# A change to a kernel

A Trainium2 kernel in raw Bass. Each change is traced through the code before it is run; then its result is given, and at the end why.

## The inputs

From the reference program:

~~~python
kernel_name = 'mk_gnn_resnorm_d2_gnn_r8_679d80'
~~~

The reference program's inputs, by name, type and shape:

~~~text
x: float32 [12500, 64]
src: int32 [400000]
dst: int32 [400000]
L0_gnn_W1: float32 [128, 128]
L0_gnn_b1: float32 [128]
L0_gnn_W2: float32 [128, 64]
L0_gnn_b2: float32 [64]
L1_gnn_W1: float32 [64, 64]
L1_gnn_b1: float32 [64]
L1_gnn_W2: float32 [64, 64]
L1_gnn_b2: float32 [64]
~~~

## The kernel

This version passes the check below. Parts that the changes do not touch are left out, as marked.

~~~python
import concourse.bass as bass
from concourse import mybir
from contextlib import ExitStack
P = 128
N_NODES, CH, HID = 12500, 64, 128
N_EDGES = 400000
NBLK = -(-N_NODES // P)
LAST = N_NODES - (NBLK - 1) * P
NC = NBLK * CH
LOGW = 12
W = 1 << LOGW
SORTED = P * W
NODE_BITS = 14
LOW = (1 << NODE_BITS) - 1
REAL = 0x20000000
PAD = 0x30000000
TILES = 16
NCH = -(-N_EDGES // (P * TILES))
NCH += NCH % 2
NT = NCH * TILES
HALF = TILES // 2
GROUPS = TILES // 4
CREDIT = 8
# ... lines 24 to 26 left out
DB = 256
NDB = NBLK * P // DB
# ... lines 29 to 33 left out
SRC_GROUP = 14
PARTS = [9, 9] + [8] * 10
SPLIT = 2048.0
# ... lines 37 to 42 stand in the diff
    ctx = ExitStack()
    with ctx:
        def sb(name, shape, dt):
            return ctx.enter_context(nc.sbuf_tensor(name, shape, dt))
        def sem(name):
            return ctx.enter_context(nc.semaphore(name))
        def dram(name, shape, dt):
            return nc.dram_tensor(name, shape, dt, kind="Internal").ap()
        d_a = dram("table_a", (NBLK * P, HID), f32)
        d_b = dram("table_b", (NBLK * P, HID), f32)
        d_h = dram("table_h", (NBLK * P, CH), f32)
        d_keys = dram("sorted_keys", (SORTED // CH, CH), f32)
        d_sub = dram("sub_heads", (P, CH), f32)
# ... lines 56 to 61 stand in the diff
        X = sb("X", [P, NC], f32)
        NE = N_EDGES // P
        EX = sb("EX", [P, NC], f32)
        HP = sb("HP", [P, NC], f32)
        arena = sb("arena", [P, 2 * W], f32)
        keyb = [arena[:, 0:W], arena[:, W:2 * W]]
        TMP = arena[:, 0:NC]
# ... lines 69 to 80 stand in the diff
        at += BCOLS * P // 2
        one_s = U[:, at:at + 7 * P].bitcast(bf16).rearrange("p (j u n) -> p j u n", j=7, u=2)
        at += 7 * P
        one_d = U[:, at:at + 7 * DB].bitcast(bf16).rearrange("p (j u n) -> p j u n", j=7, u=2)
        assert at + 7 * DB <= 15872
        CT = max(PARTS) * SB * DB // 4
        ct = [U[:, k * CT:(k + 1) * CT].bitcast(mybir.dt.float8e4) for k in range(3)]
# ... lines 88 to 93 stand in the diff
        stage = room[:, 0:PPI * P]
        stageT = room[:, PPI * P:2 * PPI * P]
        sums = room[:, 0:2 * PPI * P]
        R = sb("R", [P, 2, 512], f32)
        S = sb("S", [CH, 2, 512], f32)
        stg = sb("stg", [P, 2, 2 * TILES], i32)
        ident = sb("ident", [P, P], f32)
# ... lines 101 to 104 left out
        w2s = sb("w2s", [HID, CH], f32)
        b1r = sb("b1r", [1, 4 * P], f32)
        ones1 = sb("ones1", [1, P], f32)
        b2b = sb("b2b", [P, CH], f32)
        w_cv = sb("w_cv", [P, 3 * P], f32)
# ... lines 110 to 115 stand in the diff
        qi = sb("qi", [P, NBLK], i32)
        q = qi[:, :].bitcast(f32)
# ... lines 118 to 133 left out
        deg = sb("deg", [P, NBLK], f32)
# ... lines 135 to 138 left out
        iota_i = sb("iota_i", [P, DB], i32)
        iota_r = sb("iota_r", [P, DB], bf16)
        ones_b = sb("ones_b", [P, 1], bf16)
        ones_c = sb("ones_c", [P, 1], f32)
        zrow = sb("zrow", [1, P], bf16)
# ... lines 144 to 149 stand in the diff
        one1 = sb("one1", [1, 1], f32)
        expo = sb("expo", [P, 1], i32)
# ... lines 152 to 155 left out
        ps = ctx.enter_context(nc.psum_tensor("ps", [P, 8, 512], f32))
# ... lines 157 to 164 left out
        keys_out, back_in, masks_out = sem("keys_stored"), sem("heads_loaded"), sem("masks_stored")
        rows1_chosen, rows2_chosen, counts_ready, shifted = (sem(n) for n in (
            "sub_head_rows_chosen", "key_rows_chosen", "counts_ready", "counts_shifted"))
        g_sub, g_key, order_done = sem("sub_heads_gathered"), sem("key_rows_gathered"), sem("order_done")
        gath = [[sem(f"message_rows_gathered_{k}_{h}") for h in range(2)] for k in range(2)]
        gath_cv = [[sem(f"feature_rows_gathered_{k}_{h}") for h in range(2)] for k in range(2)]
        staged_idx = sem("indices_staged")
        t_ready, relu_done, m_ready, scan_done, o_ready, out_copied, out_free = (sem(n) for n in (
            "messages_summed", "relu_done", "columns_ready", "scanned", "rows_turned", "rows_copied", "rows_stored"))
        msk_in = [sem("mask_loaded_0"), sem("mask_loaded_1")]
        outd = [sem("rows_out_0"), sem("rows_out_1")]
        h_staged = sem("conv_nodes_staged")
        g_end, h_ready, h_out = sem("ends_gathered"), sem("features_ready"), sem("features_stored")
        var_ready, deg_ready, rooted = sem("variance_ready"), sem("degree_ready"), sem("rooted")
        shifted_down, exped, sum_ready, logged, out_ready = (sem(n) for n in (
# ... lines 180 to 185 stand in the diff
        cols_made = sem("bucket_numbers_made")
        hot_ready, count_ready, count_copied, count_free = (sem(n) for n in (
            "one_hots_ready", "counts_summed", "counts_copied", "counts_stored"))
        c_out = [sem(f"counts_out_{g}") for g in range(7)]
        deg_summed, degrees_done = sem("degrees_summed"), sem("degrees_done")
        top_ready, top_row, top_one, top_all = (sem(n) for n in (
# ... lines 192 to 196 left out
        passed = {e.engine: sem(f"passed_{n}") for n, e in (("sp", nc.sync), ("pool", nc.gpsimd), ("pe", nc.tensor), ("act", nc.scalar))}
# ... lines 198 to 206 left out
        KEY_BUF = len(plan) % 2
        NTURN = len(turn_from)
        TURNS = [0, NTURN + 1, 2 * NTURN + 1]
# ... lines 210 to 215 stand in the diff
                eng.wait_ge(signal, value)
            eng.sem_inc(passed[eng.engine], 1)
        block = ctx.enter_context(nc.Block())
        @block.sync
        def _(sp):
# ... lines 221 to 246 left out
            def sort_io(k):
# ... lines 248 to 253 left out
                sp.dma_start(headb[:], d_head.rearrange("p o -> (p o)").partition_broadcast(P)).then_inc(back_in, 16)
                if k == 1:
                    later = d_keys.rearrange("a b -> (a b)")[MOST_SAME:MOST_SAME + (P - 1) * W]
                    sp.dma_start(keyb[1 - KEY_BUF][0:P - 1, :], later.rearrange("(p w) -> p w", w=W)).then_inc(back_in, 16)
                else:
                    sp.dma_start(prevk[1:P, :], d_last[0:P - 1, :]).then_inc(back_in, 16)
# ... lines 260 to 282 stand in the diff
                    sp.dma_start(msk[k], cols.partition_broadcast(CH)).then_inc(msk_in[k], 16)
                load(0, 0)
                load(1, 1)
                rows = d_rows.rearrange("(c p k) d -> c p (k d)", p=P, k=TILES)
                with sp.Fori(0, NCH // 2, 1) as i:
                    for k in range(2):
                        c = i * 2 + k
                        g = (chunks_before + c) * GROUPS
                        sp.wait_ge(scan_done, g + (CREDIT + GROUPS))
                        load(c + 2, k)
                        if k == 1:
                            sp.wait_ge(outd[0], (chunks_before + c + 1) * 8)
                            sp.sem_inc(out_free, 1)
                        sp.wait_ge(out_copied, g + (CREDIT + GROUPS))
                        sp.dma_start(rows[bass.ds(c, 1)].rearrange("o p n -> (o p) n"), outr[:, k, :]).then_inc(outd[k], 16)
                    sp.wait_ge(outd[1], (i * 2 + (chunks_before + 2)) * 8)
                    sp.sem_inc(out_free, 1)
                landed = (chunks_before + NCH) * 8 + (chunks_before + NCH) // NCH * 16
                if isinstance(landed, int):
                    sp.wait_ge(msk_in[0], landed)
                    sp.wait_ge(msk_in[1], landed)
# ... lines 304 to 312 stand in the diff
                sort_io(2)
                with sp.Fori(0, 3, 1) as r:
                    sp.wait_ge(h_ready, r + 1)
                    sp.dma_start(d_h.rearrange("(c p) d -> p c d", p=P),
                                 HP[:, :].rearrange("p (c d) -> p c d", d=CH)).then_inc(h_out, 16)
# ... lines 318 to 331 left out
        def _(pool):
# ... lines 333 to 346 left out
            def gather(dst, table, index, signal):
                nc.gpsimd.indirect_dma_start(dst, None, table, bass.IndirectOffsetOnAxis(ap=index, axis=0)).then_inc(signal, 16)
# ... lines 349 to 369 left out
            def pass_gather(chunks_before, lots, width, per):
                with pool.Fori(0, NCH // 2, 1) as i:
                    for k in range(2):
                        c = i * 2 + k
                        used = t_ready if lots == 2 else m_ready
                        pool.wait_ge(used, (chunks_before + c) * GROUPS + (CREDIT - GROUPS))
                        for n in range(lots):
                            lst = (idx_lo[:, bass.ds(c * TILES, TILES)], idx_hi[:, bass.ds(c * TILES, TILES)])[n] \
                                if lots == 2 else idx_lo[:, bass.ds(c * TILES, TILES)]
                            nc.gpsimd.tensor_copy(stg[:, k, n * TILES:(n + 1) * TILES], lst).then_inc(staged_idx, 1)
                        hold(pool, (staged_idx, c * lots + (lots if lots == 2 else per)))
                        for t in range(TILES):
                            for n in range(lots):
                                at = (k * lots + n) * TILES * width + t * width
                                gather(arena[:, at:at + width], ((d_b, d_a)[n] if lots == 2 else d_h),
                                       stg[:, k, n * TILES + t:n * TILES + t + 1],
                                       (gath if lots == 2 else gath_cv)[k][t // HALF])
            def ends(passes):
                stored_rows = passes * NCH + CREDIT
                if isinstance(stored_rows, int):
                    pool.wait_ge(out_free, stored_rows)
                else:
                    hold(pool, (out_free, stored_rows))
# ... lines 393 to 402 stand in the diff
                with pool.Fori(0, 3, 1) as r:
                    hold(pool, (h_out, r * 16 + 16))
                    pass_gather((r + 1) * NCH, 1, CH, r * NCH + (2 * NCH + 1))
                    ends(r + 2)
            with pool.Else():
                pool.wait_ge(flag_ready, 1)
        @block.scalar
        def _(act):
# ... lines 411 to 420 left out
            def odd_banks(k):
                for n in range(NTURN + (k != 1)):
                    for b in range(1, 8, 2):
                        act.wait_ge(turned, 8 * (TURNS[k] + n) + b + 1)
                        if n < NTURN:
                            dst_cols = keyb[1 - turn_from[n]][:, b * 512:(b + 1) * 512]
                            nc.scalar.copy(dst_cols, ps[:, b, :]).then_inc(odd_copied, 1)
                        else:
                            dst_cols = by_tile[:, :, 4 * b:4 * b + 4]
                            nc.scalar.copy(dst_cols, ps[:, b, :].rearrange("p (j q) -> p q j", j=4)).then_inc(odd_copied, 1)
            odd_banks(0)
            odd_banks(1)
            for h in range(2):
# ... lines 434 to 474 stand in the diff
                nc.scalar.activation(dinv[:], e_deg[:], ACT.Sqrt).then_inc(rooted, 1)
                with act.Fori(0, 3, 1) as r:
                    copy_turned(r)
# ... lines 478 to 484 stand in the diff
                with act.Fori(0, 3, 1) as r:
                    copy_turned(r)
                    with act.Fori(0, NDB // SB, 1) as n:
                        act.wait_ge(acc_ready, r * SB + n + 1)
                        nc.scalar.copy(sums, psf[:, 0:SB * DB]).then_inc(acc_copied, 1)
            act.wait_ge(shifted_down, 1)
            nc.scalar.activation(TMP, EX[:], ACT.Exp).then_inc(exped, 1)
# ... lines 492 to 501 left out
        def _(pe):
# ... lines 503 to 519 left out
            def turns(k):
                for n in range(NTURN + (k != 1)):
                    pe.wait_ge(turn_in, TURNS[k] + n + 1)
                    from_buf = keyb[turn_from[n] if n < NTURN else KEY_BUF]
                    for b in range(8):
                        for j in range(4):
                            f = 4 * b + j
                            last = nc.tensor.transpose(ps[:, b, j * P:(j + 1) * P], from_buf[:, f * P:(f + 1) * P], ident[:])
# ... lines 528 to 534 left out
            pe.wait_ge(flag_in, 1)
            nc.tensor.matmul(ps[0:1, 1, 0:1], fl[:, 2:3], ones_c[:], start=True, stop=True).then_inc(flag_in, 1)
            for h in range(2):
                pe.wait_ge(b_shifted, h + 1)
                if h:
                    pe.wait_ge(b_copied, h)
# ... lines 541 to 599 stand in the diff
                    pe.wait_ge(h_staged, r * STEPS + k + 1)
                    for j in range(PPI):
                        last = nc.tensor.transpose(psf[:, j * P:(j + 1) * P], stage[:, j * P:(j + 1) * P], ident[:])
                    last.then_inc(t_turned, 1)
                    pe.wait_ge(t_evac, r * STEPS + k + (STEPS + 1))
                    for j in range(PPI):
# ... lines 606 to 613 stand in the diff
                with pe.Fori(0, 3, 1) as r:
                    project(r)
                    with pe.Fori(0, NCH // 2, 1) as i:
                        for k in range(2):
                            c = i * 2 + k
                            for g in range(GROUPS + 1):
                                if g in (0, GROUPS // 2):
                                    pe.wait_ge(gath_cv[k][g * 2 // GROUPS], (r * (NCH // 2) + i) * (16 * HALF) + 16 * HALF)
                                if g < GROUPS:
                                    G = ((r + 1) * NCH + c) * GROUPS + g
                                    hold(pe, (scan_done, G + (CREDIT - 1)))
                                    for t in range(4):
                                        a = k * TILES * CH + (4 * g + t) * CH
                                        last = nc.tensor.transpose(ps[0:CH, 2 + g % 2, t * P:(t + 1) * P],
# ... lines 628 to 634 stand in the diff
                with pe.Fori(0, 3, 1) as r:
                    project(r)
                    pe.wait_ge(top_ready, r + 1)
                    nc.tensor.transpose(ps[0:1, 4, 0:P], top[:], ident[:]).then_inc(top_row, 1)
                    pe.wait_ge(top_one, r + 1)
                    nc.tensor.matmul(ps[:, 4, 0:1], ones1[:], one1[:], start=True, stop=True).then_inc(top_all, 1)
# ... lines 641 to 664 left out
        def _(dve):
# ... lines 666 to 680 left out
            nc.vector.memset(low_cv[:, 1:2], 0.0)
            dve.wait_ge(made, 9)
# ... lines 683 to 688 stand in the diff
            nc.vector.tensor_scalar(sgn[:, 0:SIGNS - 1], bit[:, 0:SIGNS - 1], -2.0, 1.0, ALU.mult, ALU.add)
            dve.drain()
# ... lines 691 to 693 left out
            for h in range(2):
                hs = slice(h * CH, (h + 1) * CH)
                nc.vector.tensor_copy(w_ab[hs, (2 + h) * P:(3 + h) * P], w1b[hs, :])
                last = nc.vector.tensor_tensor(w_ab[hs, h * P:(h + 1) * P], w_ab[hs, h * P:(h + 1) * P], w1b[hs, :],
# ... lines 698 to 740 left out
            def network(k):
                turn = 0
                for n, (kind, L, d) in enumerate(plan):
# ... lines 744 to 749 left out
                    else:
                        last = network_step(kind, L, d, keyb[n % 2], keyb[(n + 1) % 2])
                        if n + 1 < len(plan) and plan[n + 1][0] == "turn":
                            last.then_inc(turn_in, 1)
                    dve.drain()
                nc.vector.tensor_copy(subh[:], keyb[KEY_BUF].rearrange("p (a b) -> p a b", b=CH)[:, :, 0]).then_inc(heads_ready, 1)
            def segments(k):
                ks, kf = keyb[KEY_BUF], kb_i[1 - KEY_BUF]
                nc.vector.tensor_scalar(kf, kb_i[KEY_BUF], NODE_BITS, None, ALU.logical_shift_right)
# ... lines 759 to 767 stand in the diff
                    nc.vector.tensor_copy(by_tile[:, :, 4 * b:4 * b + 4], ps[:, b, :].rearrange("p (j q) -> p q j", j=4))
                dve.wait_ge(odd_copied, 4 * (TURNS[k] + NTURN + 1))
# ... lines 770 to 772 left out
            def search(k, queries, op):
# ... lines 774 to 777 left out
                rows = HP[:, 0:n * CH].rearrange("p (c d) -> p c d", d=CH)
# ... lines 779 to 805 left out
            def ends(k):
                nc.vector.tensor_scalar(mu[:], cle[:, 1:], -1.0, 0.0, ALU.add, ALU.max)
                dve.drain()
                nc.vector.tensor_copy(e0[:], mu[:])
                dve.drain()
                nc.vector.tensor_scalar(e1[:], e0[:], (SORTED - 1) // (TILES * P) * (TILES * P), None, ALU.bitwise_and)
                nc.vector.tensor_scalar(e2[:], e0[:], P - 1, 4, ALU.bitwise_and, ALU.logical_shift_left)
                nc.vector.tensor_scalar(e3[:], e0[:], 7, TILES - 1, ALU.logical_shift_right, ALU.bitwise_and)
                dve.drain()
                nc.vector.tensor_tensor(e1[:], e1[:], e2[:], ALU.bitwise_or)
                dve.drain()
                nc.vector.tensor_tensor(endr[:], e1[:], e3[:], ALU.bitwise_or)
                dve.wait_ge(shifted, k + 1)
                nc.vector.tensor_tensor(cnt[:], cle[:, 1:], ps[:, 0, 0:NBLK], ALU.subtract)
                dve.drain()
                nc.vector.tensor_scalar(some[:], cnt[:], 0.0, None, ALU.is_gt).then_inc(order_done, 1)
                dve.drain()
# ... lines 823 to 839 left out
            nc.vector.tensor_tensor(mu[:, 0:BCOLS], cle[:, 1:BCOLS + 1], ps[:, 0, 0:BCOLS], ALU.subtract)
            dve.drain()
            nc.vector.tensor_reduce(fl[:, 1:2], mu[:, 0:BCOLS], AX.X, ALU.max)
# ... lines 843 to 849 stand in the diff
            nc.vector.tensor_copy(flag[:], ps[0:1, 1, 0:1]).then_inc(flag_ready, 1)
# ... lines 851 to 854 left out
            nc.vector.tensor_scalar(i2[:, 0:BCOLS], i1[:, 0:BCOLS], 1.0, None, ALU.add).then_inc(starts_ready, 1)
# ... lines 856 to 887 left out
            nc.vector.tensor_scalar(nums, turned_keys, DB - 1, None, ALU.bitwise_and)
            dve.drain()
# ... lines 890 to 921 stand in the diff
                dve.drain()
# ... lines 923 to 930 left out
                nc.vector.tensor_scalar(mu[:], sd[:], 1.0 / CH, EPS, ALU.mult, ALU.add).then_inc(var_ready, 1)
                dve.wait_ge(rooted, n)
                nc.vector.reciprocal(mu[:], sd[:])
# ... lines 934 to 940 stand in the diff
            nc.vector.tensor_tensor(TMP, EX[:], EX[:], ALU.subtract)
            nc.vector.memset(HP[:], 0.0)
# ... lines 943 to 970 left out
            def out_of(r, t, tv, n, inv):
                nc.vector.tensor_tensor(tv, tv, inv, ALU.mult)
                dve.drain()
                nc.vector.tensor_tensor(tv, tv, b_cv[:, bass.ds(r * CH, CH)][:, None, :].to_broadcast([P, n, CH]), ALU.add)
# ... lines 975 to 982 stand in the diff
                network(2)
# ... lines 984 to 1064 left out
~~~

## The check

Each version is built for the chip and then run in the instruction-level simulator with its race detector on. The run must end, and the outputs must be finite and agree with the reference within bounds. A version can fail by a data race, a semaphore race, a deadlock, NaN or inf, wrong values, a read of memory that it has not written, or a refusal by the build. The simulator fills memory that was never written with NaN and refuses most reads of bytes that still belong to an earlier tile.

## Change 1, to the kernel above

~~~diff
--- before.py
+++ after.py
@@ -37,6 +37,7 @@
 PAIRS = NBLK // 2
 PPI = 7
 SIGNS = 8
+WINDOW_END = NBLK * P - P
 def gnn(nc, x, src, dst, w1, b1, w2, b2, cw1, cb1, cw2, cb2, out):
     f32, bf16, i32, f16 = mybir.dt.float32, mybir.dt.bfloat16, mybir.dt.int32, mybir.dt.float16
     ALU, ACT, AX = mybir.AluOpType, mybir.ActivationFunctionType, mybir.AxisListType
@@ -56,6 +57,8 @@
         d_head = dram("heads", (P, 1), f32)
         d_last = dram("last_keys", (P, 1), f32)
         d_keep = dram("keep", (1, SORTED), bf16)
+        d_local = dram("local_sources", (1, SORTED), bf16)
+        d_first = dram("window_firsts", (P, 2), i32)
         d_pen = dram("penalty", (1, SORTED), bf16)
         d_rows = dram("scan_rows", (NT * P, CH), f32)
         d_count = dram("edge_counts", (NDB, P, NBLK * DB // 2), bf16)
@@ -69,12 +72,15 @@
         U = sb("U", [P, 15872], f32)
         idx_lo = U[:, 0:NT].bitcast(i32)
         idx_hi = U[:, NT:2 * NT].bitcast(i32)
+        loc = [U[:, NT + k * TILES * P // 2:NT + (k + 1) * TILES * P // 2].bitcast(bf16) for k in range(2)]
+        one_a = [U[:, NT + TILES * P + k * 512:NT + TILES * P + (k + 1) * 512] for k in range(2)]
         at = 2 * NT
         msk_all = U[:, at:at + TILES * P].bitcast(bf16)
         msk = [msk_all[0:CH, k * TILES * P:(k + 1) * TILES * P] for k in range(2)]
         at += TILES * P
         keep = U[:, at:at + W // 2].bitcast(bf16)
         pen = U[:, at + W // 2:at + W].bitcast(bf16)
+        local = U[:, at + W:at + W + W // 2].bitcast(bf16)
         vS = U[:, at:at + BCOLS * P // 2].bitcast(bf16)
         at += BCOLS * P // 2
         vD = U[:, at:at + BCOLS * P // 2].bitcast(bf16)
@@ -88,6 +94,8 @@
         ct_load = [U[:, k * CT:(k + 1) * CT].bitcast(bf16) for k in range(3)]
         ctile = arena[:, 0:7 * SRC_GROUP * DB // 4].bitcast(mybir.dt.float8e4).rearrange("p (g n) -> p g n", g=7)
         ctile_out = arena[:, 0:7 * SRC_GROUP * DB // 4].bitcast(bf16).rearrange("p (g n) -> p g n", g=7)
+        rows_b = HP[:, 0:2 * TILES * HID].rearrange("p (k t d) -> p k t d", k=2, t=TILES)
+        window = [HP[:, (2 * TILES + k) * HID:(2 * TILES + k + 1) * HID] for k in range(2)]
         parts = arena[:, 0:NC].bitcast(f16).rearrange("p (c n) -> p c n", n=P)
         room = sb("room", [P, 2 * TILES * CH], f32)
         outr = room[:, :].rearrange("p (k n) -> p k n", k=2)
@@ -110,6 +118,7 @@
         b_cv = sb("b_cv", [P, 3 * CH], f32)
         low_cv = sb("low_cv", [P, 3], f32)
         pcol = sb("pcol", [P, 1], i32)
+        pcolf = sb("pcolf", [P, 1], f32)
         bit = sb("bit", [P, SIGNS], i32)
         sgn = sb("sgn", [P, SIGNS], f32)
         flip = sb("flip", [P, SIGNS], f32)
@@ -144,6 +153,9 @@
         orow = sb("orow", [1, 512], bf16)
         join = sb("join", [P, CH], f32)
         fl = sb("fl", [P, 4], f32)
+        win = sb("win", [P, 2], i32)
+        win_top = sb("win_top", [P, 2], i32)
+        firsts = iota_i[0:1, :]
         flag = sb("flag", [1, 1], i32)
         top = sb("top", [P, 1], f32)
         row1 = sb("row1", [1, P], f32)
@@ -180,6 +192,8 @@
             "logits_shifted", "exponentiated", "sum_ready", "logarithm_done", "output_ready"))
         stored = sem("output_stored")
         ex_free = sem("ex_free")
+        firsts_in, one_a_ready = sem("window_firsts_loaded"), sem("one_hot_sources_ready")
+        win_in = [sem("window_loaded_0"), sem("window_loaded_1")]
         flag_in, flag_ready = sem("overflows_found"), sem("path_chosen")
         starts_ready, g_pairs, b_shifted, b_turned, b_copied, b_ready = (sem(n) for n in (
             "bucket_rows_chosen", "bucket_rows_gathered", "buckets_aligned", "buckets_turned", "buckets_copied", "bucket_columns_ready"))
@@ -210,6 +224,12 @@
         QCOLS = [NBLK, BCOLS, NBLK]
         QUERIED = [0, NBLK, NBLK + BCOLS]
         STEPS = PAIRS // PPI
+        FUSED = NCH // NDB
+        PHASES = GROUPS + 2
+        BPAIRS = NBLK // 2
+        def share(c, g):
+            f = c * PHASES + g
+            return range(f * BPAIRS // (FUSED * PHASES), (f + 1) * BPAIRS // (FUSED * PHASES))
         by_tile = keyb[1 - KEY_BUF].rearrange("p (q f) -> p q f", q=P)
         def hold(eng, *waits):
             for signal, value in waits:
@@ -260,23 +280,16 @@
                     sp.wait_ge(masks_ready, k // 2 + 1)
                     rows, t = (d_pen, pen) if k == 0 else (d_keep, keep)
                     sp.dma_start(rows.rearrange("o (p w) -> (o p) w", p=P), t).then_inc(masks_out, 16)
-                    sp.wait_ge(masks_out, k // 2 * 16 + 16)
+                    if k == 0:
+                        sp.dma_start(d_local.rearrange("o (p w) -> (o p) w", p=P), local).then_inc(masks_out, 16)
+                        sp.dma_start(d_first, win[:]).then_inc(masks_out, 16)
+                    sp.wait_ge(masks_out, 48 + k // 2 * 16)
+                    if k == 0:
+                        sp.dma_start(firsts, d_first.rearrange("(o p) k -> o (p k)", o=1)).then_inc(firsts_in, 16)
             sort_io(0)
             sp.wait_ge(order_done, 1)
             load_edges()
             sort_io(1)
-            sp.sem_inc(count_free, CREDIT)
-            with sp.Fori(0, NDB, 1) as d:
-                for g in range(7):
-                    hold(sp, (count_copied, d * 49 + (g * 7 + 7 + CREDIT)))
-                    half = SRC_GROUP * DB // 2
-                    sp.dma_start(d_count[bass.ds(d, 1), :, g * half:(g + 1) * half].rearrange("o p n -> (o p) n"),
-                                 ctile_out[:, g, :]).then_inc(c_out[g], 16)
-                    if g:
-                        sp.wait_ge(c_out[g - 1], d * 16 + 16)
-                        sp.sem_inc(count_free, 1)
-                sp.wait_ge(c_out[6], d * 16 + 16)
-                sp.sem_inc(count_free, 1)
             def pass_io(mask_row, chunks_before):
                 def load(c, k):
                     cols = mask_row[bass.ds(c * (TILES * P), TILES * P)]
@@ -304,9 +317,52 @@
                 else:
                     hold(sp, (msk_in[0], landed), (msk_in[1], landed))
             sp.sem_inc(out_free, CREDIT)
-            pass_io(d_pen[0, :], 0)
+            sp.sem_inc(count_free, CREDIT)
+            sp.wait_ge(firsts_in, 16)
             sp.wait_ge(flag_ready, 1)
+            sp.wait_ge(order_done, 2)
             general = sp.value_load(flag[0:1, 0:1])
+            with sp.If(general > 0):
+                pass_io(d_pen[0, :], 0)
+            with sp.Else():
+                rows = d_rows.rearrange("(c p k) d -> c p (k d)", p=P, k=TILES)
+                def load(c, k):
+                    edges = bass.ds(c * (TILES * P), TILES * P)
+                    first = sp.value_load(firsts[:, bass.ds(c, 1)], min_val=0, max_val=WINDOW_END)
+                    sp.dma_start(msk[k], d_pen[0, edges].partition_broadcast(CH)).then_inc(msk_in[k], 16)
+                    sp.dma_start(loc[k], d_local[0, edges].partition_broadcast(P)).then_inc(win_in[k], 16)
+                    sp.dma_start(window[k], d_a[bass.ds(first, P), :]).then_inc(win_in[k], 16)
+                load(0, 0)
+                load(1, 1)
+                with sp.Fori(0, NDB, 1) as d:
+                    stored_lots = 0
+                    for n in range(FUSED):
+                        c, k = d * FUSED + n, n % 2
+                        g = c * GROUPS
+                        sp.wait_ge(t_ready, g + (CREDIT + GROUPS))
+                        sp.wait_ge(scan_done, g + (CREDIT + GROUPS))
+                        load(c + 2, k)
+                        if n:
+                            sp.wait_ge(outd[1 - k], d * (FUSED * 8) + (n + 1) // 2 * 16)
+                            sp.sem_inc(out_free, 1)
+                        hold(sp, (out_copied, g + (CREDIT + GROUPS)))
+                        sp.dma_start(rows[bass.ds(c, 1)].rearrange("o p n -> (o p) n"), outr[:, k, :]).then_inc(outd[k], 16)
+                        for lot in range(stored_lots, share(n, PHASES - 1).stop // 7):
+                            hold(sp, (count_copied, d * BPAIRS + (lot * 7 + 7 + CREDIT)))
+                            half = SRC_GROUP * DB // 2
+                            sp.dma_start(d_count[bass.ds(d, 1), :, lot * half:(lot + 1) * half].rearrange("o p n -> (o p) n"),
+                                         ctile_out[:, lot, :]).then_inc(c_out[lot], 16)
+                            if lot:
+                                sp.wait_ge(c_out[lot - 1], d * 16 + 16)
+                                sp.sem_inc(count_free, 1)
+                            stored_lots = lot + 1
+                    sp.wait_ge(outd[1], d * (FUSED * 8) + FUSED * 8)
+                    sp.sem_inc(out_free, 1)
+                    sp.wait_ge(c_out[6], d * 16 + 16)
+                    sp.sem_inc(count_free, 1)
+                for k in range(2):
+                    sp.wait_ge(msk_in[k], NCH * 8 + 16)
+                    sp.wait_ge(win_in[k], NCH * 16 + 32)
             with sp.If(general > 0):
                 sp.wait_ge(ex_free, 1)
                 load_edges()
@@ -393,10 +449,20 @@
                 for c in range(NBLK):
                     gather(EX[:, c * CH:(c + 1) * CH], d_rows, endr[:, c:c + 1], g_end)
             pool.wait_ge(order_done, 2)
-            pass_gather(0, 2, HID, 0)
-            ends(1)
             pool.wait_ge(flag_ready, 1)
             general = pool.value_load(flag[0:1, 0:1])
+            with pool.If(general > 0):
+                pass_gather(0, 2, HID, 0)
+            with pool.Else():
+                with pool.Fori(0, NDB, 1) as d:
+                    for n in range(FUSED):
+                        c, k = d * FUSED + n, n % 2
+                        pool.wait_ge(t_ready, c * GROUPS + (CREDIT - GROUPS))
+                        nc.gpsimd.tensor_copy(stg[:, k, 0:TILES], idx_lo[:, bass.ds(c * TILES, TILES)]).then_inc(staged_idx, 1)
+                        hold(pool, (staged_idx, c + 1))
+                        for t in range(TILES):
+                            gather(rows_b[:, k, t, :], d_b, stg[:, k, t:t + 1], gath[k][t // HALF])
+            ends(1)
             with pool.If(general > 0):
                 search_rows(2)
                 pool.wait_ge(order_done, 3)
@@ -434,41 +500,52 @@
                 act.wait_ge(b_turned, h + 1)
                 half = BCOLS // 2 * P
                 nc.scalar.copy(arena[:, h * half:(h + 1) * half], psf[:, 0:half]).then_inc(b_copied, 1)
-            act.wait_ge(b_ready, 1)
-            act.sem_inc(count_copied, CREDIT)
-            with act.Fori(0, NDB, 1) as d:
-                for g in range(7):
-                    act.wait_ge(count_free, d * 7 + (g + 1 + CREDIT - 7))
-                    for j in range(7):
-                        hold(act, (count_ready, d * 49 + (g * 7 + j + 1 + CREDIT)))
-                        nc.scalar.copy(ctile[:, g, j * 512:(j + 1) * 512], ps[:, j, :], saturate=False).then_inc(count_copied, 1)
-            def copy_rows(c, k, g, before):
+            def copy_rows(c, k, g, before, bank):
                 G = (before + c) * GROUPS + g
                 act.wait_ge(o_ready, G + (CREDIT + 1))
                 if g == 0:
                     act.wait_ge(out_free, before + c + (CREDIT - 1))
-                nc.scalar.copy(outr[:, k, g * 4 * CH:(g + 1) * 4 * CH], ps[:, 4 + g % 2, 0:4 * CH]).then_inc(out_copied, 1)
+                nc.scalar.copy(outr[:, k, g * 4 * CH:(g + 1) * 4 * CH], ps[:, bank, 0:4 * CH]).then_inc(out_copied, 1)
             act.sem_inc(relu_done, CREDIT)
             act.sem_inc(out_copied, CREDIT)
-            with act.Fori(0, NCH // 2, 1) as i:
-                for k in range(2):
-                    c = i * 2 + k
-                    for g in range(GROUPS + 2):
-                        if g < GROUPS:
-                            G = c * GROUPS + g
-                            act.wait_ge(t_ready, G + (CREDIT + 1))
-                            act.wait_ge(m_ready, G + (CREDIT - 1))
-                            nc.scalar.activation(R[:, g % 2, :], ps[:, g % 2, :], ACT.Relu).then_inc(relu_done, 1)
-                        if g >= 2:
-                            copy_rows(c, k, g - 2, 0)
+            act.sem_inc(count_copied, CREDIT)
+            def relu(c, g):
+                G = c * GROUPS + g
+                act.wait_ge(t_ready, G + (CREDIT + 1))
+                act.wait_ge(m_ready, G + (CREDIT - 1))
+                nc.scalar.activation(R[:, g % 2, :], ps[:, g % 2, :], ACT.Relu).then_inc(relu_done, 1)
+            act.wait_ge(b_ready, 1)
+            act.wait_ge(flag_ready, 1)
+            general = act.value_load(flag[0:1, 0:1])
+            with act.If(general > 0):
+                with act.Fori(0, NCH // 2, 1) as i:
+                    for k in range(2):
+                        for g in range(PHASES):
+                            if g < GROUPS:
+                                relu(i * 2 + k, g)
+                            if g >= 2:
+                                copy_rows(i * 2 + k, k, g - 2, 0, 4 + g % 2)
+            with act.Else():
+                with act.Fori(0, NDB, 1) as d:
+                    for n in range(FUSED):
+                        c, k = d * FUSED + n, n % 2
+                        for g in range(PHASES):
+                            if g < GROUPS:
+                                relu(c, g)
+                            if g >= 2:
+                                copy_rows(c, k, g - 2, 0, 4)
+                            for m in share(n, g):
+                                if m % 7 == 0:
+                                    act.wait_ge(count_free, d * 7 + (m // 7 + 1 + CREDIT - 7))
+                                hold(act, (count_ready, d * BPAIRS + (m + 1 + CREDIT)))
+                                nc.scalar.copy(ctile[:, m // 7, m % 7 * 512:(m % 7 + 1) * 512], ps[:, 5 + m % 2, :],
+                                               saturate=False).then_inc(count_copied, 1)
             act.wait_ge(var_ready, 1)
             nc.scalar.activation(sd[:], mu[:], ACT.Sqrt).then_inc(rooted, 1)
             def copy_turned(r):
                 with act.Fori(0, STEPS, 1) as k:
                     act.wait_ge(t_turned, r * STEPS + k + (STEPS + 1))
                     nc.scalar.copy(stageT[:], psf[:, 0:PPI * P]).then_inc(t_evac, 1)
-            act.wait_ge(flag_ready, 1)
-            general = act.value_load(flag[0:1, 0:1])
             with act.If(general > 0):
                 odd_banks(2)
                 act.wait_ge(deg_ready, 1)
@@ -478,7 +555,7 @@
                     with act.Fori(0, NCH // 2, 1) as i:
                         for k in range(2):
                             for g in range(GROUPS):
-                                copy_rows(i * 2 + k, k, g, (r + 1) * NCH)
+                                copy_rows(i * 2 + k, k, g, (r + 1) * NCH, 4 + g % 2)
             with act.Else():
                 act.wait_ge(deg_ready, 1)
                 nc.scalar.activation(dinv[:], e_deg[:], ACT.Sqrt).then_inc(rooted, 1)
@@ -541,59 +618,79 @@
                 for c in range(BCOLS // 2):
                     last = nc.tensor.transpose(psf[:, c * P:(c + 1) * P], HP[:, c * 2 * P:c * 2 * P + P], ident[:])
                 last.then_inc(b_turned, 1)
-            pe.wait_ge(b_ready, 1)
-            nc.tensor.matmul(ps[:, 7, 0:NBLK], zrow[:], orow[:, 0:NBLK], start=True, stop=False)
+            pe.wait_ge(order_done, 2)
             pe.sem_inc(count_ready, CREDIT)
-            with pe.Fori(0, NDB, 1) as d:
-                for g in range(7):
-                    for j in range(7):
-                        m = g * 7 + j
-                        pe.wait_ge(hot_ready, d * 49 + (m + 1))
-                        hold(pe, (count_copied, d * 49 + (m + 1 + CREDIT - 7)))
-                        for u in range(2):
-                            for half in range(2):
-                                nc.tensor.matmul(ps[:, 7, bass.ds(d * 2 + half, 1)], one_d[:, j, u, half * P:(half + 1) * P],
-                                                 ones_b[:], start=False, stop=False)
-                            last = nc.tensor.matmul(ps[:, j, u * DB:(u + 1) * DB], one_s[:, j, u, :], one_d[:, j, u, :],
-                                                    start=True, stop=True)
-                        last.then_inc(count_ready, 1)
-            nc.tensor.matmul(ps[:, 7, 0:NBLK], zrow[:], orow[:, 0:NBLK], start=False, stop=True).then_inc(deg_summed, 1)
-            pe.wait_ge(order_done, 2)
             pe.sem_inc(t_ready, CREDIT)
             pe.sem_inc(m_ready, CREDIT)
             pe.sem_inc(o_ready, CREDIT)
-            def sum_messages(c, k, g):
+            def second_product(c, g):
                 G = c * GROUPS + g
-                pe.wait_ge(relu_done, G + (CREDIT - 1))
+                pe.wait_ge(relu_done, G + (CREDIT + 1))
+                pe.wait_ge(scan_done, G + (CREDIT - 1))
+                nc.tensor.matmul(ps[0:CH, 2 + g % 2, :], w2s[:], R[:, g % 2, :], start=True, stop=True).then_inc(m_ready, 1)
+            def rows_back(c, g, before, bank, banks):
+                G = (before + c) * GROUPS + g
+                hold(pe, (scan_done, G + (CREDIT + 1)), (out_copied, G + (CREDIT + 1 - banks)))
                 for t in range(4):
-                    o = ps[:, g % 2, t * P:(t + 1) * P]
-                    for n in range(2):
-                        a = (k * 2 + n) * TILES * HID + (4 * g + t) * HID
-                        last = nc.tensor.matmul(o, arena[:, a:a + HID], ident[:], start=n == 0, stop=n == 1)
-                last.then_inc(t_ready, 1)
-            def rows_back(c, g, before):
-                G = (before + c) * GROUPS + g
-                hold(pe, (scan_done, G + (CREDIT + 1)), (out_copied, G + (CREDIT - 1)))
-                for t in range(4):
-                    last = nc.tensor.transpose(ps[:, 4 + g % 2, t * CH:(t + 1) * CH], S[:, g % 2, t * P:(t + 1) * P],
+                    last = nc.tensor.transpose(ps[:, bank, t * CH:(t + 1) * CH], S[:, g % 2, t * P:(t + 1) * P],
                                                ident[0:CH, 0:CH])
                 last.then_inc(o_ready, 1)
-            with pe.Fori(0, NCH // 2, 1) as i:
-                for k in range(2):
-                    c = i * 2 + k
-                    for g in range(GROUPS + 2):
-                        if g in (0, GROUPS // 2):
-                            pe.wait_ge(gath[k][g * 2 // GROUPS], i * (32 * HALF) + 32 * HALF)
-                        if g < GROUPS:
-                            sum_messages(c, k, g)
-                        if 0 <= g - 1 < GROUPS:
-                            G = c * GROUPS + g - 1
-                            pe.wait_ge(relu_done, G + (CREDIT + 1))
-                            pe.wait_ge(scan_done, G + (CREDIT - 1))
-                            nc.tensor.matmul(ps[0:CH, 2 + (g - 1) % 2, :], w2s[:], R[:, (g - 1) % 2, :],
-                                             start=True, stop=True).then_inc(m_ready, 1)
-                        if g >= 2:
-                            rows_back(c, g - 2, 0)
+            pe.wait_ge(flag_ready, 1)
+            general = pe.value_load(flag[0:1, 0:1])
+            with pe.If(general > 0):
+                with pe.Fori(0, NCH // 2, 1) as i:
+                    for k in range(2):
+                        c = i * 2 + k
+                        for g in range(PHASES):
+                            if g in (0, GROUPS // 2):
+                                pe.wait_ge(gath[k][g * 2 // GROUPS], i * (32 * HALF) + 32 * HALF)
+                            if g < GROUPS:
+                                pe.wait_ge(relu_done, c * GROUPS + (g + CREDIT - 1))
+                                for t in range(4):
+                                    o = ps[:, g % 2, t * P:(t + 1) * P]
+                                    for n in range(2):
+                                        a = (k * 2 + n) * TILES * HID + (4 * g + t) * HID
+                                        last = nc.tensor.matmul(o, arena[:, a:a + HID], ident[:], start=n == 0, stop=n == 1)
+                                last.then_inc(t_ready, 1)
+                            if 0 <= g - 1 < GROUPS:
+                                second_product(c, g - 1)
+                            if g >= 2:
+                                rows_back(c, g - 2, 0, 4 + g % 2, 2)
+            with pe.Else():
+                nc.tensor.matmul(ps[:, 7, 0:NBLK], zrow[:], orow[:, 0:NBLK], start=True, stop=False)
+                with pe.Fori(0, NDB, 1) as d:
+                    for n in range(FUSED):
+                        c, k = d * FUSED + n, n % 2
+                        for g in range(PHASES):
+                            if g < GROUPS:
+                                G = c * GROUPS + g
+                                pe.wait_ge(relu_done, G + (CREDIT - 1))
+                                if g == 0:
+                                    pe.wait_ge(win_in[k], d * (FUSED * 16) + (n // 2 + 1) * 32)
+                                hold(pe, (one_a_ready, G + 1))
+                                nc.tensor.matmul(ps[:, g % 2, :], window[k], one_a[g % 2], start=True, stop=False)
+                                if g in (0, GROUPS // 2):
+                                    hold(pe, (gath[k][g * 2 // GROUPS], d * (FUSED * 8 * HALF) + (n // 2 + 1) * 16 * HALF))
+                                for t in range(4):
+                                    last = nc.tensor.matmul(ps[:, g % 2, t * P:(t + 1) * P], rows_b[:, k, 4 * g + t, :],
+                                                            ident[:], start=False, stop=t == 3)
+                                last.then_inc(t_ready, 1)
+                            if 0 <= g - 1 < GROUPS:
+                                second_product(c, g - 1)
+                            if g >= 2:
+                                rows_back(c, g - 2, 0, 4, 1)
+                            for m in share(n, g):
+                                pe.wait_ge(hot_ready, d * BPAIRS + (m + 1))
+                                hold(pe, (count_copied, d * BPAIRS + (CREDIT + max(m - 1, 0))))
+                                for u in range(2):
+                                    for half in range(2):
+                                        nc.tensor.matmul(ps[:, 7, bass.ds(d * 2 + half, 1)],
+                                                         one_d[:, m % 7, u, half * P:(half + 1) * P],
+                                                         ones_b[:], start=False, stop=False)
+                                    last = nc.tensor.matmul(ps[:, 5 + m % 2, u * DB:(u + 1) * DB], one_s[:, m % 7, u, :],
+                                                            one_d[:, m % 7, u, :], start=True, stop=True)
+                                last.then_inc(count_ready, 1)
+                nc.tensor.matmul(ps[:, 7, 0:NBLK], zrow[:], orow[:, 0:NBLK], start=False, stop=True).then_inc(deg_summed, 1)
             pe.wait_ge(ld_cw, 144)
             def project(r):
                 with pe.Fori(0, STEPS, 1) as k:
@@ -606,8 +703,6 @@
                         last = nc.tensor.matmul(psf[:, 1024 + j * P:1024 + (j + 1) * P], stageT[:, j * P:(j + 1) * P],
                                                 w_cv[:, bass.ds(r * P, P)], start=True, stop=True)
                     last.then_inc(t_proj, 1)
-            pe.wait_ge(flag_ready, 1)
-            general = pe.value_load(flag[0:1, 0:1])
             with pe.If(general > 0):
                 turns(2)
                 pe.wait_ge(order_done, 3)
@@ -628,7 +723,7 @@
                                                                    arena[:, a:a + CH], ident[:])
                                     last.then_inc(m_ready, 1)
                                 if g >= 1:
-                                    rows_back(c, g - 1, (r + 1) * NCH)
+                                    rows_back(c, g - 1, (r + 1) * NCH, 4 + (g - 1) % 2, 2)
             with pe.Else():
                 pe.sem_inc(ct_used, CREDIT)
                 BANKS = [(b * 512, min(512, SB * DB - b * 512)) for b in range(-(-SB * DB // 512))]
@@ -683,6 +778,7 @@
             nc.vector.tensor_scalar(qi[:], qi[:], NODE_BITS, REAL | LOW, ALU.logical_shift_left, ALU.bitwise_or)
             nc.vector.tensor_scalar(qbi[:], qbi[:], 15, REAL, ALU.logical_shift_left, ALU.bitwise_or)
             nc.vector.tensor_copy(iota_r[:], iota_i[:])
+            nc.vector.tensor_copy(pcolf[:], pcol[:])
             for j in range(SIGNS - 1):
                 nc.vector.tensor_scalar(bit[:, j:j + 1], pcol[:], j, 1, ALU.logical_shift_right, ALU.bitwise_and)
             dve.drain()
@@ -759,9 +855,26 @@
                 dve.wait_ge(back_in, k * 32 + 32)
                 nc.vector.tensor_scalar(prevh[:], prevk[:].bitcast(i32), NODE_BITS, None, ALU.logical_shift_right)
                 dve.drain()
+                hi = EX[:, 0:W].bitcast(i32)
+                if k == 0:
+                    nc.vector.tensor_scalar(hi, kf, LOW, None, ALU.bitwise_and)
                 nc.vector.tensor_tensor(keep[:, 1:W], kf[:, 1:W], kf[:, 0:W - 1], ALU.is_equal)
                 nc.vector.tensor_tensor(keep[:, 0:1], kf[:, 0:1], prevh[:], ALU.is_equal).then_inc(turn_in, 1)
                 dve.drain()
+                if k == 0:
+                    half = W // 2
+                    assert half == TILES * P
+                    hi2 = hi.rearrange("p (c n) -> p c n", n=half)
+                    nc.vector.tensor_scalar(win[:], hi2[:, :, 0], WINDOW_END, None, ALU.min)
+                    nc.vector.tensor_reduce(win_top[:], hi2, AX.X, ALU.max)
+                    dve.drain()
+                    nc.vector.tensor_tensor(local.rearrange("p (c n) -> p c n", n=half), hi2,
+                                            win[:, :, None].to_broadcast([P, 2, half]), ALU.subtract)
+                    nc.vector.tensor_tensor(win_top[:], win_top[:], win[:], ALU.subtract)
+                    dve.drain()
+                    nc.vector.tensor_reduce(fl[:, 3:4], win_top[:], AX.X, ALU.max)
+                    dve.drain()
+                    nc.vector.tensor_scalar(fl[:, 3:4], fl[:, 3:4], float(P - 1), None, ALU.is_gt)
                 nc.vector.tensor_scalar(pen[:, :], keep[:, :], 2 * BIG, -BIG, ALU.mult, ALU.add).then_inc(masks_ready, 1)
                 for b in range(0, 8, 2):
                     dve.wait_ge(turned, 8 * (TURNS[k] + NTURN) + b + 1)
@@ -843,7 +956,7 @@
             dve.drain()
             nc.vector.tensor_scalar(fl[:, 1:2], fl[:, 1:2], float(MOST), None, ALU.is_gt)
             dve.drain()
-            nc.vector.tensor_tensor(fl[:, 2:3], fl[:, 0:1], fl[:, 1:2], ALU.add).then_inc(flag_in, 1)
+            nc.vector.tensor_reduce(fl[:, 2:3], fl[:, :], AX.X, ALU.max).then_inc(flag_in, 1)
             nc.vector.tensor_copy(e0[:, 0:BCOLS], cle[:, 1:BCOLS + 1])
             dve.drain()
             dve.wait_ge(flag_in, 2)
@@ -890,32 +1003,20 @@
             nc.vector.scalar_tensor_tensor(HP[:, 0:NBC], nums, 1.0, EX[:, 0:NBC], ALU.add, ALU.mult)
             dve.drain()
             nc.vector.tensor_scalar(vD, HP[:, 0:NBC], -1.0, None, ALU.add).then_inc(b_ready, 1)
-            dve.drain()
-            with dve.Fori(0, NDB, 1) as d:
-                for m in range(49):
-                    dve.wait_ge(count_ready, d * 49 + (m + 1 + CREDIT - 7))
-                    for u in range(2):
-                        b = d * NBLK + (2 * m + u)
-                        nc.vector.tensor_scalar(one_s[:, m % 7, u, :], iota_r[:, 0:P], vS[:, bass.ds(b, 1)], None, ALU.is_equal)
-                        last = nc.vector.tensor_scalar(one_d[:, m % 7, u, :], iota_r[:], vD[:, bass.ds(b, 1)], None, ALU.is_equal)
-                    last.then_inc(hot_ready, 1)
-            dve.wait_ge(deg_summed, 1)
-            nc.vector.tensor_copy(deg[:], ps[:, 7, 0:NBLK])
-            dve.wait_ge(count_copied, NDB * 49 + CREDIT)
-            dve.wait_ge(count_free, NDB * 7 + CREDIT)
             dve.drain().then_inc(order_done, 1)
+            def scan(G, k, g, op0, op1):
+                dve.wait_ge(m_ready, G + (CREDIT + 1))
+                dve.wait_ge(o_ready, G + (CREDIT - 1))
+                dve.wait_ge(scan_done, G + CREDIT)
+                nc.vector.tensor_tensor_scan(S[:, g % 2, :], msk[k][:, g * 512:(g + 1) * 512],
+                                             ps[0:CH, 2 + g % 2, :], S[:, 1 - g % 2, 511:512],
+                                             op0, op1).then_inc(scan_done, 1)
             def scans(before, op0, op1):
                 with dve.Fori(0, NCH // 2, 1) as i:
                     for k in range(2):
                         dve.wait_ge(msk_in[k], (i * 2 + before + 2) * 8 + before // NCH * 16)
                         for g in range(GROUPS):
-                            G = (i * 2 + before + k) * GROUPS + g
-                            dve.wait_ge(m_ready, G + (CREDIT + 1))
-                            dve.wait_ge(o_ready, G + (CREDIT - 1))
-                            dve.wait_ge(scan_done, G + CREDIT)
-                            nc.vector.tensor_tensor_scan(S[:, g % 2, :], msk[k][:, g * 512:(g + 1) * 512],
-                                                         ps[0:CH, 2 + g % 2, :], S[:, 1 - g % 2, 511:512],
-                                                         op0, op1).then_inc(scan_done, 1)
+                            scan((i * 2 + before + k) * GROUPS + g, k, g, op0, op1)
             def layer_norm(t, n):
                 tv = nodes(t)
                 nc.vector.tensor_reduce(mu[:], tv, AX.X, ALU.add)
@@ -934,7 +1035,35 @@
                 dve.drain()
                 return nc.vector.tensor_tensor(tv, tv, bc_in(mu), ALU.mult)
             dve.sem_inc(scan_done, CREDIT)
-            scans(0, ALU.min, ALU.max)
+            dve.wait_ge(flag_ready, 1)
+            general = dve.value_load(flag[0:1, 0:1])
+            with dve.If(general > 0):
+                scans(0, ALU.min, ALU.max)
+            with dve.Else():
+                with dve.Fori(0, NDB, 1) as d:
+                    for n in range(FUSED):
+                        c, k = d * FUSED + n, n % 2
+                        dve.wait_ge(msk_in[k], d * (FUSED * 8) + (n // 2 + 1) * 16)
+                        dve.wait_ge(win_in[k], d * (FUSED * 16) + (n // 2 + 1) * 32)
+                        for g in range(PHASES):
+                            if g < GROUPS:
+                                dve.wait_ge(t_ready, c * GROUPS + (g + CREDIT - 1))
+                                nc.vector.tensor_scalar(one_a[g % 2], loc[k][:, g * 512:(g + 1) * 512], pcolf[:], None,
+                                                        ALU.is_equal).then_inc(one_a_ready, 1)
+                            for m in share(n, g):
+                                dve.wait_ge(count_ready, d * BPAIRS + (m + 1 + CREDIT - 7))
+                                for u in range(2):
+                                    b = d * NBLK + (2 * m + u)
+                                    nc.vector.tensor_scalar(one_s[:, m % 7, u, :], iota_r[:, 0:P], vS[:, bass.ds(b, 1)],
+                                                            None, ALU.is_equal)
+                                    last = nc.vector.tensor_scalar(one_d[:, m % 7, u, :], iota_r[:], vD[:, bass.ds(b, 1)],
+                                                                   None, ALU.is_equal)
+                                last.then_inc(hot_ready, 1)
+                            if 0 <= g - 1 < GROUPS:
+                                scan(c * GROUPS + (g - 1), k, g - 1, ALU.min, ALU.max)
+                dve.wait_ge(deg_summed, 1)
+                nc.vector.tensor_copy(deg[:], ps[:, 7, 0:NBLK])
+                dve.wait_ge(count_free, NDB * 7 + CREDIT)
             dve.wait_ge(g_end, 16 * NBLK)
             nc.vector.tensor_tensor(nodes(EX), nodes(EX), bc_out(b2b), ALU.add)
             dve.drain()
@@ -975,8 +1104,6 @@
                 dve.drain()
                 nc.vector.tensor_scalar(t, t, low_cv[:, bass.ds(r, 1)], None, ALU.max)
                 dve.drain()
-            dve.wait_ge(flag_ready, 1)
-            general = dve.value_load(flag[0:1, 0:1])
             with dve.If(general > 0):
                 dve.drain().then_inc(ex_free, 1)
                 pair_keys(2, e_dst, e_src)
~~~

### Trace

1. The hunks in order.
- WINDOW_END = 98*128-128 = 12416.
- DRAM tables d_local [1, 524288] and d_first [128, 2].
- Views in U: loc, one_a, local. Views in HP: rows_b, window. New tiles pcolf, win, win_top; firsts is iota_i row 0.
- Semaphores firsts_in, one_a_ready, win_in[2].
- FUSED = 196/49 = 4, PHASES = 6, BPAIRS = 49, share().
- SP: three stores in sort_io(0), the firsts load, the count stores merged with the message pass, and an If/Else on the flag.
- Pool: the fast path gathers d_b only, into HP.
- Act, PE, DVE: counts and messages merged; banks 0-1 sums, 2-3 second product, 4 rows, 5-6 counts, 7 degrees.
- DVE: windows in segments(0), a flag by tensor_reduce, and an earlier value_load.

2. Space in U, in fp32 columns. NT = 3136. loc is 3136..5184 and one_a 5184..6208, below 6272. msk is 6272..8320, keep ..10368, pen ..12416, local 12416..14464. The asserted layout ends at 15872 if BCOLS = 38: vS 8320..10752, vD ..13184, one_s ..14080, one_d ..15872. local overlaps vD, one_s and the start of one_d. Are they written before its store ends? SP has `sp.wait_ge(masks_out, 48 + k // 2 * 16)`, and 48 is the full count of three stores. SP starts the k=1 loads of back_in later, and DVE waits for those before the buckets. Ordered. For k=2 the value is 64, which four stores give.

3. Windows. Partition p holds 4096 keys, so two chunks of 2048, and d_first flattened gives chunk 2p+k. Prefetch reaches chunk 197, below 256. Pads shift to 0xC000, and `& LOW` gives 0: the local value in chunk 195 is about -12416, so no partition matches and the sum stays finite. Values 0..127 are exact in bf16. win and local each have a drain before the masks_ready increment. firsts replaces row 0 of iota_i after iota_r was copied; SP waits `firsts_in, 16` before value_load. pcolf is written at setup from pcol.

4. Flag. `nc.vector.tensor_reduce(fl[:, 2:3], fl[:, :], AX.X, ALU.max)` reads column 2, its own output, before any printed write. Columns 1 and 3 are written in the print; column 0 was already read by the removed add. Whether an omitted line clears all of fl is not shown. If none does, this is a read of unwritten bytes. It remains a doubt, since the deciding line is left out.

5. Semaphore counts, fast path. Per d, each k gets two loads: msk_in 2*16 = 32 = FUSED*8, win_in 2*32 = 64 = FUSED*16. At d=0, n=0: win_in 32; n=2: 64; d=48, n=3: 3072+64 = 3136. gath adds 8*16 = 128 per half chunk, and PE waits d*256 + (n//2+1)*128. Pool waits t_ready c*4+4, so chunk c-2 is summed before rows_b[k] and stg[k] are reused. load(c+2, k) follows t_ready and scan_done of c, so window, loc and msk are free and both consumers have passed their waits.

6. PSUM and slots. Bank g%2: relu_done G+7 means relu G-2 finished. one_a slot: t_ready G+7 means sum G-2 finished. Rows use bank 4: `out_copied, G + (CREDIT + 1 - banks)` with banks=1 is G+8, all earlier copies. Counts: m=48 and the next d's m=0 both use bank 5; m=0 waits d*49+8, all earlier copies. m=2 waits one more, freeing bank 5. One-hot slot m%7 waits count_ready d*49+m+2, which is pair m-7. The first matmul starts a full 512-column bank, and four 128-column pieces add to it; the bits stay set for that group. Bank 7 keeps its own zero matmul at the start.

7. Can the five queues lock? share gives two or three pairs a phase. PE phase g: sum g, second product g-1, rows g-2, pairs. DVE: one_a g, one-hots, scan g-1. Act: relu g, copy g-2, pair copies. PE's sum needs one_a g, DVE's first act; scan g-1 needs PE's second product, which does not need this phase's pairs. Act's pair copies follow its rows copy, whose o_ready PE gave before the pairs. SP's lots stop at 12//7 = 1, 24//7 = 3, 5, 7 by chunk, all copied by that chunk's last phase. count_free for next d's lot 0 needs d*7+2, which SP gives at lot 1 earlier. out_free for chunk c is c+7, given at the latest while SP handles c-1. No cycle.

8. End of the pass. In the last d (48), n=2 calls load(196, 0) and n=3 calls load(197, 1). Each issues `sp.dma_start(window[k], d_a[bass.ds(first, P), :]).then_inc(win_in[k], 16)`, writing HP columns 4096..4352. Who waits for them? DVE's last win_in wait is 3136, chunk 195. Only SP waits for 3168: `sp.wait_ge(win_in[k], NCH * 16 + 32)`, after its final `sp.sem_inc(out_free, 1)` and `sp.sem_inc(count_free, 1)`.

9. What does DVE do next? It waits deg_summed, `count_free, NDB * 7 + CREDIT` and g_end, then adds b2b and runs `nc.vector.memset(HP[:], 0.0)`. count_free reaches 351 before SP's win_in wait. g_end comes from Pool's ends(1), released by out_free 204, also given before that wait. deg_summed comes from PE, whose win_in waits also stop at 3136. So no chain leads from completion of the last two window loads to the memset: two writes of the same HP bytes.

10. Could queue order help? The row store of chunk 195 is issued after load(197) on SP, and its outd is awaited. The Trainium skill states that a completion is not FIFO per issuing engine and that placing DMAs on one queue does not substitute for waiting on the first one's semaphore; its strongly ordered increment holds per SDMA engine, and a detector working from semaphores need not credit that. The loc prefetch into U is different: SP itself awaits it before its later loads there.

11. Other rest checks: SP's last waits cover t_ready, scans and all copied counts, so reuse of U by later count loads is ordered. ctile in arena is stored before TMP is written, by count_free. Matmul operands are f32 with f32, and the one-hots bf16 with bf16.

12. Weighing: the unordered prefetch into HP against the memset stands on every schedule as a missing edge. The fl column 2 read is met earlier but hinges on an unseen line. The forecast is a data race on HP, with a clean run possible if DMA queue order is credited.

Verdict before the run: it fails with a data race (chance of passing: 36 in 100).

### Result

The version passed the check.

## Why change 1 passed

A near version failed with a data race:

~~~text
RaceCondition: Single-core race (core 0)
WRITE(arena) without proper synchronization with prior op READ(arena) which is DVE instruction #623, but this WRITE is only synchronized with DVE instructions through #622.
Prior Instruction I-9148 : DVE TensorScalarPtr out=[dt.int32@EX_set:[[6272, 128], [1, 4096]]] in=[dt.int32@arena_set+4096:[[8192, 128], [1, 4096]], 16383] op0=AluOpType.bitwise_and reverse0=False op1=AluOpType.bypass reverse1=False apply_transpose=False is_tensor_scalar_addr=False is_scalar_tensor_tensor=False is_tensor_tensor_scan=False negate_second_output=False 
[cut]
~~~

From that version to this one:

~~~diff
--- before.py
+++ after.py
@@ -856,13 +856,13 @@
                 nc.vector.tensor_scalar(prevh[:], prevk[:].bitcast(i32), NODE_BITS, None, ALU.logical_shift_right)
                 dve.drain()
+                hi = EX[:, 0:W].bitcast(i32)
+                if k == 0:
+                    nc.vector.tensor_scalar(hi, kf, LOW, None, ALU.bitwise_and)
                 nc.vector.tensor_tensor(keep[:, 1:W], kf[:, 1:W], kf[:, 0:W - 1], ALU.is_equal)
                 nc.vector.tensor_tensor(keep[:, 0:1], kf[:, 0:1], prevh[:], ALU.is_equal).then_inc(turn_in, 1)
                 dve.drain()
                 if k == 0:
-                    hi = EX[:, 0:W].bitcast(i32)
                     half = W // 2
                     assert half == TILES * P
-                    nc.vector.tensor_scalar(hi, kf, LOW, None, ALU.bitwise_and)
-                    dve.drain()
                     hi2 = hi.rearrange("p (c n) -> p c n", n=half)
                     nc.vector.tensor_scalar(win[:], hi2[:, :, 0], WINDOW_END, None, ALU.min)
~~~

The riskiest place is the new read of `kf` in `segments(0)`. `kf` is `kb_i[1 - KEY_BUF]`, and `by_tile` is a view of `keyb[1 - KEY_BUF]`: the same arena half.

The `turn_in` increment on the second `keep` compare releases PE's transposes. Their `turned` then lets the scalar queue's `odd_banks` copy into `by_tile`, with no later wait on DVE.

The near version read `kf` with `LOW` after that increment and the drain. Its message names that instruction: DVE #623 reads arena at +4096 with scalar 16383, into EX, while the write is ordered only through #622. The writer is cut; it is likely an `odd_banks` copy.

In the passing version, `nc.vector.tensor_scalar(hi, kf, LOW, None, ALU.bitwise_and)` stands before both compares. The increment follows it on the in-order DVE queue, so the same chain covers the read. The removed drain is not missed: the one after the compares still separates `hi` from the reads through `hi2`.

Before the change, the only printed `kf` reads after its definition were the two compares, ending at the increment. The rule comes from the message: a write is ordered after DVE work only up to the instruction whose signal it follows.

On a chip. No chip run of this version is shown, and a pass in the simulator leaves that open.

The trace in hindsight. Step 10 went wrong. It rejected the row store's completion as cover for the `window[k]` loads, citing "not FIFO per issuing engine". That warning concerns a later DMA on fewer engines.

Here both DMAs span 128 rows or partitions, so by the Trainium skill's rule each uses all 16 engines. The store `rows[bass.ds(c, 1)]` of chunk 195 is issued on SP after `load(c + 2, k)`. Each engine's increment is a strongly ordered write that lands after that engine's earlier writes.

SP's full wait on `outd[1]` precedes the last `sp.sem_inc(out_free, 1)`, which brings the count to 8 + 49·4 = 204. Pool's `ends(1)` waits for that, and DVE waits `g_end` before the memset. So "no chain" in step 9 is also false, and so is step 12's "missing edge", which rests on it. That the simulator uses this same reasoning is likely, not shown.

Step 3 went through `segments(0)` but never asked whether `kf` is still read after `turn_in`. Step 4's doubt about `fl` did not materialise in this run.

To carry over. When a new read of a shared buffer is added near a semaphore increment that frees it, check that the read stands before that increment on its queue. Before calling a DMA unordered, compare the engine counts of it and of a later awaited DMA issued on the same queue, since a full count on all 16 engines covers that queue's earlier writes there.
